# A change to a kernel

A Trainium2 kernel in raw Bass. Each change is traced through the code before it is run; then its result is given, and at the end why.

## The inputs

From the reference program:

~~~python
kernel_name = 'mk_decoder_preln_d1_seqx_r4_251c52'
~~~

The reference program's inputs, by name, type and shape:

~~~text
x: float32 [4, 1024, 256]
ctx_1024: float32 [4, 77, 256]
L0_attn_qkv_w: float32 [768, 256]
L0_attn_qkv_b: float32 [768]
L0_attn_proj_w: float32 [256, 256]
L0_attn_proj_b: float32 [256]
L0_xattn_Wk: float32 [256, 256]
L0_xattn_Wv: float32 [256, 256]
L0_xattn_bv: float32 [256]
L0_xattn_Wq: float32 [256, 256]
L0_xattn_bq: float32 [256]
L0_xattn_Wo: float32 [256, 256]
L0_xattn_bo: float32 [256]
L0_ffn_norm_weight: float32 [256]
L0_ffn_router_w: float32 [8, 256]
L0_ffn_router_b: float32 [8]
L0_ffn_fc1_w: float32 [8, 1024, 256]
L0_ffn_fc1_b: float32 [8, 1024]
L0_ffn_fc2_w: float32 [8, 256, 1024]
L0_ffn_fc2_b: float32 [8, 256]
~~~

## The kernel

This version passes the check below. Parts that the changes do not touch are left out, as marked.

~~~python
import numpy as np
from contextlib import ExitStack
import concourse.bass as bass
from concourse import mybir
from concourse.alu_op_type import AluOpType as ALU
ACT = mybir.ActivationFunctionType
AX = mybir.AxisListType
F32 = mybir.dt.float32
BF16 = mybir.dt.bfloat16
I32 = mybir.dt.int32
F32R = mybir.dt.float32r
P = 128
B, L, C = 4, 1024, 256
T = B * L
H, D = 16, 16
SK = 77
E, FF = 8, 1024
CAP = T // E
KC = C // P
CH = 512
NT = CH // P
G = 4
NG = H // G
KT = L // P
# ... lines 25 to 28 left out
VW = 32
EPS = 1e-5
MAGIC = float(0x5F3759DF)
CW = ("wp", "wk", "wv", "wq", "wo", "wr", "bp", "bo", "nw", "br", "bv", "bq")
class Chain:
    def __init__(self, eng, sem, base):
        self.eng, self.sem, self.base, self.n = eng, sem, base, 0
    def __call__(self, ins):
        ins.then_inc(self.sem, 1)
        self.n += 1
        self.eng.wait_ge(self.sem, self.base + self.n)
def turns(eng, turn, n):
    turn(0)
    with eng.Fori(1, n) as i:
# ... lines 43 to 50 left out
def rsqrt(v, step, y, x, t):
    guess(v, step, y, x, t)
    for _ in range(3):
        newton(v, step, y, x, t)
def statistics(v, step, x, st, mv, ve, scale=1.0, eps=EPS):
    for t in range(NT):
        ins = v.bn_stats(st[:, t, :], x[:, t, :])
        if t == NT - 1:
            step(ins)
    v.memset(ve, 0.0)
    for t in range(NT):
        ins = v.bn_aggr(mv[:, t, :], st[:, t, :])
# ... lines 63 to 69 stand in the diff
        sem = lambda n: ctx.enter_context(nc.semaphore(n))
# ... lines 71 to 103 stand in the diff
        s_pa = sem("a_leading_part")
        s_pb = sem("a_trailing_part")
        s_v0 = sem("a_v_filled")
        s_dch = sem("a_dve_step")
        s_pch = sem("a_pool_step")
        block = ctx.enter_context(nc.Block())
        def after(eng, s, n):
            if n > 0:
                eng.wait_ge(s, n)
        def store_v(sp, c):
            i, h = c // 2, c % 2
            sp.dma_start(vst[i][:, NT * h:NT * h + NT, :],
                         vsb[:, h].rearrange("p t h d -> p t (h d)")).then_inc(s_vs[h], 16)
        def store_qk(sp, c):
            i, h = c // 2, c % 2
            half = slice(CH * h, CH * h + CH)
            for f in range(4):
                for m in (1, 0):
                    dst = (qst, kst)[f // 2][i][8 * (f % 2):8 * (f % 2) + 8, 16 * m:16 * m + 16, half]
                    sp.dma_start(dst, parts[:, f, m, half].bitcast(F32)).then_inc(s_qs[h], 16)
        def last_stores(sp):
# ... lines 125 to 142 stand in the diff
                if c == J - 4:
                    for h in range(2):
                        sp.wait_ge(s_vs[h], 16)
                        sp.wait_ge(s_qs[h], 128)
                    sp.wait_ge(s_clear0, 4)
                if J - 4 <= c < J - 1:
                    load_group(sp, *group0, qst, kst, vst, 0, 0, part=c - J + 4)
        @block.scalar
# ... lines 151 to 168 stand in the diff
                    after(act, s_qs[c % 2], 128 * (c // 2))
                act.wait_ge(s_rt, n + 1)
                at = slice(CH * (c % 2) + P * t, CH * (c % 2) + P * t + P)
                nc.scalar.activation(parts[:, :, 0, at], ps[:, 6 + n % 2, :].rearrange("p (f n) -> p f n", f=4),
# ... lines 173 to 194 stand in the diff
        def _(dve):
            v = nc.vector
# ... lines 197 to 229 stand in the diff
                dve.wait_ge(s_pa, n + 1)
# ... lines 231 to 255 stand in the diff
            for n, a in enumerate(group0[:2]):
# ... lines 257 to 266 stand in the diff
                    ss = sn[:, n % KT, u::2].unsqueeze(1).to_broadcast([P, 2 * H, D // 2])
# ... lines 268 to 273 stand in the diff
        def _(pe):
            mm = nc.tensor.matmul
# ... lines 276 to 281 stand in the diff
                                  is_transpose=True, start=True, stop=True)
# ... lines 283 to 295 stand in the diff
                pe.wait_ge(s_rot, n + 1)
                after(pe, s_pb, n - 1)
                for f in range(4):
                    last = mm(ps[:, 6 + q, P * f:P * f + P], rot[:, c % 2, t, P * f:P * f + P], ident[:],
                              is_transpose=True, start=True, stop=True)
# ... lines 301 to 307 stand in the diff
                    project(NT * c + t)
                    if NT * c + t >= LAG:
                        rotated(NT * c + t - LAG)
                    if t == 1 and c + 1 < J:
# ... lines 312 to 317 stand in the diff
    for r in range(2):
        g.memset(a[HR * r + RZ:HR * r + HR, :, :].bitcast(F32), 0.0).then_inc(s, 1)
        pool.wait_ge(s, n + r + 1)
def load_group(sp, q, k, v, s_ld, qst, kst, vst, b, g, part=None):
    for s in range(2):
        if part not in (None, s):
            continue
        heads = slice(G * g + s, G * g + G, 2)
        for dst, src, runs in ((q, qst, ((0, 0, 16), (16, 0, 32))), (k, kst, ((0, 0, 32), (32, 0, 16)))):
            for to, lo, n in runs:
                sp.dma_start(dst[HR * s + to:HR * s + to + n, :, :].bitcast(F32),
                             src[b][heads][:, lo:lo + n, :].rearrange("h r n -> r h n")).then_inc(s_ld, 16)
    if part in (None, 2):
# ... lines 331 to 340 stand in the diff
    for n in ("b1", "b2", "w1", "w2"):
        if wait:
            wait(n)
        if n == "w1":
            sp.dma_start(ew[n][:], wts[n][e].rearrange("(k p) f -> p k f", p=P)).then_inc(s_ew[n], 16)
        elif n == "w2":
            sp.dma_start(ew[n][:], wts[n][e].rearrange("(f p) c -> p f c", p=P)).then_inc(s_ew[n], 16)
        elif n == "b1":
            sp.dma_start(ew[n][:, x], wts[n][e]).then_inc(s_ew[n][x], 16)
        else:
            sp.dma_start(ew[n][:, x], wts[n][e].partition_broadcast(P)).then_inc(s_ew[n][x], 16)
class Tail:
    def __init__(self, sb, sem, ost, dsum):
        self.ost, self.dsum = ost, dsum
        self.osb, self.rb, self.att = [sb(n, [P, 2, CH]) for n in ("b_out", "b_rec_spread", "b_att")]
        self.sT, self.rT = [sb(n, [P, 2, D]) for n in ("b_sums", "b_rec")]
# ... lines 357 to 359 left out
    def sums(self, sp, n, x):
        sp.wait_ge(self.s_oe, n + 1)
        for j in range(G):
            sp.dma_start(self.sT[VW * j:VW * j + VW, x, :], self.osb[VW * j + D:VW * j + D + 1, x, :])\
# ... lines 364 to 367 left out
    def spread(self, sp, n, x):
        sp.wait_ge(self.s_rec, n + 1)
        sp.dma_start(self.dsum[x].rearrange("j (p c) -> (j p) c", c=D), self.rT[:, x, :]).then_inc(self.s_ro, 16)
        sp.wait_ge(self.s_ro, 16 * n + 16)
        for j in range(G):
            sp.dma_start(self.rb[VW * j:VW * j + D, x, :], self.dsum[x][j:j + 1, :].to_broadcast([D, CH]))\
                .then_inc(self.s_rb, 16)
    def scale(self, pool, g, n, x, done):
# ... lines 376 to 385 left out
def attend(nc, ps, ident, group0, s_clear0, stores, last_stores, tail, cw, s_cw, wts, qst, kst, vst):
    ctx = ExitStack()
    with ctx:
        sb = lambda n, s, d=F32: ctx.enter_context(nc.sbuf_tensor(n, s, d))
        sem = lambda n: ctx.enter_context(nc.semaphore(n))
        two = lambda n: [sem(f"{n}0"), sem(f"{n}1")]
# ... lines 392 to 403 left out
        s_clear = [s_clear0] + [sem(f"b_pad_cleared{g}") for g in range(1, NG)]
        s_one = [sem(f"b_minus_rows_in{g}") for g in range(NG)]
        s_zero = sem("b_max_cleared")
        s_ld = [group0[3]] + [sem(f"b_loaded{g}") for g in range(1, NG)]
# ... lines 408 to 461 left out
        def _(sp):
            def rows(g, h):
# ... lines 464 to 469 left out
            def ones(g):
                sp.wait_ge(s_clear[g], 4)
                for s in range(2):
                    sp.dma_start(ks[g][HR * s + RS:HR * s + HR, :, :].bitcast(F32)
                                 .rearrange("r p (h c) -> r (p h) c", c=CH),
                                 minus[:].unsqueeze(1).to_broadcast([2, 2 * L // CH, CH])).then_inc(s_one[g], 16)
# ... lines 476 to 482 left out
            def body(i, first, last):
                n = before(i, first)
                for hg in range(NH):
# ... lines 486 to 493 left out
                    if not (last and hg == NH - 1):
                        sp.wait_ge(s_ra, n["rows"] + hg + 1)
# ... lines 496 to 505 left out
        def _(act):
            def take(m, x):
                act.wait_ge(s_pv, KT * (m + 1))
                if not (isinstance(m, int) and m < 2):
                    act.wait_ge(s_att, m - 1)
                nc.scalar.activation(osb[:, x, :], ps[:, PV, :], ACT.Copy).then_inc(s_oe, 1)
            def body(i, first, last):
                for hg in range(NH):
                    for kt in range(KT):
# ... lines 515 to 517 left out
                        for u in range(2):
# ... lines 519 to 521 left out
                            nc.scalar.activation(pr[:, S % NP, u], ps[:, 2 * u:2 * u + 2, :], ACT.Exp,
                                                 scale=D ** -0.5).then_inc(s_ex[u], 1)
# ... lines 524 to 526 left out
        def _(pool):
            g_ = nc.gpsimd
            def load(b, g):
                load_group(pool, qs[g], ks[g], vs[g], s_ld[g] if g else s_again, qst, kst, vst, b, g)
            g_.memset(minus[:], -1.0).then_inc(s_minus, 1)
            pool.wait_ge(s_minus, 1)
            for h in range(2):
                pool.wait_ge(stores[2][h], 16 * (B - 1))
                pool.wait_ge(stores[3][h], 128 * (B - 1))
# ... lines 536 to 566 left out
        def _(dve):
# ... lines 568 to 577 left out
            def rows(n, m, last):
# ... lines 579 to 582 left out
                v.tensor_tensor(mT[:, 1, :], rows_, mT[:, 0, :].bitcast(F32), ALU.subtract).then_inc(s_ra, 1)
# ... lines 584 to 609 left out
        def _(pe):
            def free(n, items, m):
                if m >= NR:
# ... lines 613 to 615 left out
                    else:
                        pe.wait_ge(s_ra, n["rows"] + count(lead, "rows"))
                elif "items" in n:
                    pe.wait_ge(s_mr, n["max"])
                    pe.wait_ge(s_ra, n["rows"])
            def maxima(k, n, items, m, last):
# ... lines 622 to 627 left out
                nc.tensor.matmul(ps[:, bank(last), :], qs[g][stack, p, at:at + P],
                                 ks[g][stack, p, CH * kh:CH * kh + CH], start=True, stop=True).then_inc(s_mm, 1)
            def rows(hg, n, items, m, last):
# ... lines 631 to 702 left out
def cross_attend(nc, ps, ident, tail, cw, s_w, ew, s_ew, sums, s_sum, lg, x, ost, wts, out, xrow):
    ctx = ExitStack()
    with ctx:
        sb = lambda n, s, d=F32: ctx.enter_context(nc.sbuf_tensor(n, s, d))
        sem = lambda n: ctx.enter_context(nc.semaphore(n))
        two = lambda n: [sem(f"{n}0"), sem(f"{n}1")]
        wp, wk, wv, wq, wo, wr, bp, bo, nw, br, bv, bq = [cw[n] for n in CW]
        J = 2 * B
        NS = J + 2
# ... lines 712 to 715 left out
        ones = sb("c_ones", [P, P])
# ... lines 717 to 730 left out
        xn = sb("c_xn", [P, 2, NT, C])
        z = sb("c_z", [P, 2, NT, C])
        attT = sb("c_attT", [P, 2, KC, CH])
        xnT = sb("c_xnT", [P, KC, CH])
        pT = sb("c_probsT", [SK, CH])
        st = sb("c_st", [P, 2 * NT, 6])
        mv = sb("c_mv", [P, NS, 2 * NT, 2])
        ve, rs, nm = [sb(f"c_{n}", [P, NS, 2 * NT]) for n in ("ve", "rs", "nm")]
        tm = sb("c_tm", [P, 2 * NT])
# ... lines 740 to 777 left out
        def after(eng, s, n):
            if n > 0:
                eng.wait_ge(s, n)
        @block.sync
        def _(sp):
            def load(j):
                b, q = j // 2, j % 2
                after(sp, s_m1, 2 * j - 2)
                if j == J - 2:
                    for h in range(2):
                        sp.wait_ge(tail.s_os[h], 16 * G * B * NG)
                sp.dma_start(attT[:, q], ost[b][q].rearrange("k p n -> p k n")).then_inc(s_at[q], 16)
                after(sp, s_xb, j - 1)
                sp.dma_start(xs[:, q], x[b, q].rearrange("t p c -> p t c")).then_inc(s_xi[q], 16)
            sp.dma_start(cT[:], wts["ctxT"]).then_inc(s_cx, 16)
            load(0)
            load(1)
            tail.sums(sp, LAST, 1)
            tail.spread(sp, LAST, 1)
            load_expert(sp, ew, s_ew, wts, 0, 0)
            for n in range(2):
                sp.dma_start(sums[n][:], wts[("blk", "low")[n]]).then_inc(s_sum, 16)
            tail.store(sp, LAST, B - 1, NG - 1, 1)
            for s in range(NS + 1):
                if s + 2 < J:
                    load(s + 2)
# ... lines 804 to 814 left out
        @block.scalar
        def _(act):
            copy = lambda o, a, **k: nc.scalar.activation(o, a, ACT.Copy, **k)
            def normalise(o, a, n, m, s):
                for t in range(NT):
                    u = NT * m + t
# ... lines 821 to 827 stand in the diff
            for e in range(KC):
                act.wait_ge(s_vp, e + 1)
                nc.scalar.activation(vp[:, e, :], ps[:, 2 + e, 0:ALLK], ACT.Identity, bias=bv[:, e:e + 1])\
                    .then_inc(s_vpe, 1)
            for k in range(KC):
                act.wait_ge(s_kq, k + 1)
                copy(kqw[:, :, k, 0:SK], ps[:, 6 + k, 0:ALLK].rearrange("p (b n) -> p b n", b=B), scale=C ** -0.5)\
# ... lines 835 to 837 left out
            copy(cb[:, :, 0:SK], ps[:, 0, 0:ALLK].rearrange("p (b n) -> p b n", b=B), scale=C ** -0.5)
            copy(csum[:], ps[:, 0, ALLK:ALLK + E]).then_inc(s_kqe, 1)
            def fold_values():
                for c in range(KC):
                    act.wait_ge(s_vt, c + 1)
                    nc.scalar.activation(voT[:, c, :], ps[:, 2 + c, 0:ALLK], ACT.Identity, bias=bo[:, c:c + 1])\
                        .then_inc(s_vte, 1)
                for g in range(2):
                    act.wait_ge(s_vo, g + 1)
                    copy(vo[:, 2 * g:2 * g + 2, :], ps[0:SK, (3, 7)[g], :].rearrange("p (b c) -> p b c", c=C))\
                        .then_inc(s_voe, 1)
                act.wait_ge(s_vo, 3)
                copy(vw[:], ps[0:SK, 2, 0:B * E].rearrange("p (b e) -> p b e", e=E)).then_inc(s_voe, 1)
            for s in range(NS + 1):
                if 0 <= s - 2 < J:
                    act.wait_ge(s_tp, s - 1)
                    copy(pT[:], ps[0:SK, 2, :]).then_inc(s_tpe, 1)
                if 0 <= s - 1 < J:
                    j = s - 1
                    act.wait_ge(s_st, s)
                    normalise(xn[:, j % 2], x1[:, j % 3], j, 0, s_na)
                if 0 <= s - 1 < J:
                    act.wait_ge(s_tn, s)
                    for k in range(KC):
                        last = copy(xnT[:, k, :], ps[:, k, :])
# ... lines 863 to 865 left out
                if 0 <= s - 3:
                    j = s - 3
                    act.wait_ge(s_st, s)
                    after(act, s_sr[j % 2], 16 * (j // 2))
                    normalise(z[:, j % 2], x2[:, j % 2], j + 2, 1, s_nb)
                if 0 <= s - 1 < J:
                    j = s - 1
                    act.wait_ge(s_mx, s)
                    for t in range(NT):
                        last = nc.scalar.activation(pe_[:, j % 2, t, :], sc[:, j, t, 0:SK], ACT.Exp,
                                                    bias=mx[:, j % 2, t:t + 1])
                    last.then_inc(s_ex, 1)
        @block.gpsimd
# ... lines 879 to 885 stand in the diff
                g.tensor_tensor(xb[:, j % 2], xs[:, j % 2], bp[:].unsqueeze(1).to_broadcast([P, NT, C]), ALU.add)\
                    .then_inc(s_xb, 1)
            bias(0)
            bias(1)
            tail.scale(pool, g, LAST, 1, NG * B)
            for j in range(2, J):
                bias(j)
        @block.vector
        def _(dve):
            v = nc.vector
            chain = Chain(dve, s_ch, 0)
# ... lines 897 to 903 stand in the diff
            v.tensor_copy(kqw[:, :, :, SK:SW], wrn[:].unsqueeze(1).to_broadcast([P, B, KC, E])).then_inc(s_set, 1)
            dve.wait_ge(s_one, 1)
            for k in range(KC):
                ins = v.tensor_scalar(bqb[:, k, :], ones[:], bq[:, k:k + 1], None, ALU.mult)
            ins.then_inc(s_set, 1)
            dve.wait_ge(s_set, 4)
# ... lines 910 to 916 left out
            def moments(m, a):
                for t in range(NT):
                    ins = v.bn_stats(st[:, NT * m + t, :], a[:, t, :])
                return ins
            def probabilities(j):
                x = j % 2
                dve.wait_ge(s_ex, j + 1)
                chain(v.tensor_reduce(sm[:, x], pe_[:, x], AX.X, ALU.add))
                chain(v.reciprocal(rc[:, x], sm[:, x]))
                v.tensor_tensor(pn[:, x], pe_[:, x], rc[:, x].unsqueeze(2).to_broadcast([P, NT, SK]),
                                ALU.mult).then_inc(s_pn, 1)
            for s in range(NS):
                first, second = s < J, 0 <= s - 2
                if first:
                    dve.wait_ge(s_xb, s + 1)
                    residual(s_m1, s_m1e, s, (4, 5), xb[:, s % 2], x1[:, s % 3])
                    ins = moments(0, x1[:, s % 3])
                if second:
                    j = s - 2
                    after(dve, s_so[j % 2], 16 * (j // 2))
                    after(dve, s_nb, j - 1)
                    residual(s_m2, s_m2e, j, (3, 7), x1[:, j % 3], x2[:, j % 2])
                    ins = moments(1, x2[:, j % 2])
                chain(ins)
                u = slice(0 if first else NT, 2 * NT if second else NT)
                for t in range(u.start, u.stop):
                    ins = v.bn_aggr(mv[:, s, t, :], st[:, t, :])
                chain(ins)
# ... lines 945 to 953 left out
                if 0 <= s - 1 < J:
# ... lines 955 to 958 left out
                    v.tensor_tensor(sc[:, j, :, 0:w], ps[:, 6, 0:NT * SZ].rearrange("p (t n) -> p t n", t=NT)[:, :, 0:w],
                                    cb[:, j // 2, 0:w].unsqueeze(1).to_broadcast([P, NT, w]), ALU.add).then_inc(s_sce, 1)
                    dve.wait_ge(s_sce, s)
                    v.tensor_reduce(mx[:, j % 2], sc[:, j, :, 0:SK], AX.X, ALU.max, negate=True).then_inc(s_mx, 1)
                newton(v, chain, *root)
                if 0 <= s - 1 < J:
                    probabilities(s - 1)
                newton(v, chain, *root)
                v.scalar_tensor_tensor(nm[:, s, u], mv[:, s, u, 0], -1.0, rs[:, s, u], ALU.mult, ALU.mult)\
                    .then_inc(s_st, 1)
            dve.wait_ge(s_sc, J + 1)
            ones_, twos = slice(0, NT), slice(NT, 2 * NT)
            v.tensor_copy(sc[:, J, :, SW:SZ], ps[:, 6, 0:NT * SZ].rearrange("p (t n) -> p t n", t=NT)[:, :, SW:SZ])
            v.tensor_tensor(ru[:], ve[:, 0:J, ones_], rs[:, 0:J, ones_], ALU.mult)
            chain(v.tensor_tensor(dm[:], mv[:, 0:J, ones_, 0], mv[:, 2:NS, twos, 0], ALU.subtract))
            over = lambda a: a.unsqueeze(3).to_broadcast([P, J, NT, E])
            v.tensor_tensor(lb[:], over(dm[:]), csum[:].unsqueeze(1).unsqueeze(1).to_broadcast([P, J, NT, E]), ALU.mult)
            chain(v.tensor_tensor(la[:], sc[:, 0:J, :, SK:SW], over(ru[:]), ALU.mult))
            chain(v.tensor_tensor(lb[:], lb[:], sc[:, 1:J + 1, :, SW:SZ], ALU.add))
            chain(v.tensor_tensor(la[:], la[:], lb[:], ALU.add))
            chain(v.tensor_tensor(la[:], la[:], over(rs[:, 2:NS, twos]), ALU.mult))
            v.tensor_tensor(lg[:].rearrange("p (j t) e -> p j t e", t=NT), la[:],
                            br[:].unsqueeze(1).unsqueeze(1).to_broadcast([P, J, NT, E]), ALU.add)
        @block.tensor
        def _(pe):
            mm = nc.tensor.matmul
            def product(o, ops):
                for m, (a, b) in enumerate(ops):
                    last = mm(o, a, b, start=(m == 0), stop=(m == len(ops) - 1))
                return last
            def project(j):
                q = j % 2
                pe.wait_ge(s_at[q], 16 * (j // 2) + 16)
                for t in range(NT):
                    if t % 2 == 0:
                        after(pe, s_m1e, 2 * j - 1 + t // 2)
                    last = product(ps[:, 4 + t // 2, C * (t % 2):C * (t % 2) + C],
# ... lines 996 to 1002 stand in the diff
            project(0)
            for e in range(KC):
                product(ps[:, 2 + e, 0:ALLK], [(wv[:, k, P * e:P * e + P], cT[:, k, :]) for k in range(KC)])\
                    .then_inc(s_vp, 1)
            pe.wait_ge(s_kpe, KC)
            for c in range(KC):
                product(ps[:, 6 + c, 0:ALLK], [(wq[:, k, P * c:P * c + P], kp[:, k, :]) for k in range(KC)])\
# ... lines 1010 to 1012 left out
            product(ps[:, 0, ALLK:ALLK + E], [(ones[:], wrn[:, k, :]) for k in range(KC)]).then_inc(s_kq, 1)
            def fold_values():
                pe.wait_ge(s_vpe, KC)
                for c in range(KC):
                    product(ps[:, 2 + c, 0:ALLK], [(wo[:, k, P * c:P * c + P], vp[:, k, :]) for k in range(KC)])\
                        .then_inc(s_vt, 1)
                pe.wait_ge(s_vte, KC)
                for b in range(B):
                    for c in range(KC):
                        last = mm(ps[0:SK, (3, 7)[b // 2], C * (b % 2) + P * c:C * (b % 2) + P * c + P],
                                  voT[:, c, SK * b:SK * b + SK], ident[:], is_transpose=True, start=True, stop=True)
# ... lines 1024 to 1029 left out
            for s in range(NS):
                if 0 <= s - 2 < J:
                    pe.wait_ge(s_pn, s - 1)
                    after(pe, s_tpe, s - 2)
                    for t in range(NT):
                        last = mm(ps[0:SK, 2, P * t:P * t + P], pn[:, s % 2, t, :], ident[:],
# ... lines 1036 to 1038 left out
                if 0 <= s - 2 < J:
                    j = s - 2
                    pe.wait_ge(s_tpe, s - 1)
                    for t in range(NT):
                        if t % 2 == 0:
                            after(pe, s_m2e, 2 * j - 1 + t // 2)
# ... lines 1045 to 1079 left out
def experts(nc, ps, ident, ew, s_w, sums, s_in, lg, nw, xrow, wts, out):
    ctx = ExitStack()
    with ctx:
        sb = lambda n, s, d=F32: ctx.enter_context(nc.sbuf_tensor(n, s, d))
        sem = lambda n: ctx.enter_context(nc.semaphore(n))
        two = lambda n: [sem(f"{n}0"), sem(f"{n}1")]
        NTT = T // P
# ... lines 1087 to 1115 left out
        one = sb("d_one", [P, 2 * P], BF16)
# ... lines 1117 to 1134 left out
        wr = sb("d_wr", [P, E * NTT])
# ... lines 1136 to 1147 left out
        xh, xl = [sb(f"e_xT{n}", [P, KC, CAP], F32R) for n in ("h", "l")]
# ... lines 1149 to 1180 left out
        s_xh = sem("e_xT_leading_ready")
# ... lines 1182 to 1198 left out
        def _(sp):
            def turn(i):
                for x in range(2):
# ... lines 1202 to 1208 left out
                    load_expert(sp, ew, s_w, wts, n + 1, 1 - x, lambda kind: waits[kind]())
# ... lines 1210 to 1214 left out
        def _(act):
# ... lines 1216 to 1219 left out
            def split_w1(n):
                act.wait_ge(s_w["w1"], 16 * n + 16)
# ... lines 1222 to 1226 left out
            def split_w2(n, x, last):
                act.wait_ge(s_w["w2"], 16 * n + 16)
                if not (isinstance(n, int) and n < 2):
                    act.wait_ge(s_f2, 2 * n - 2)
                nc.scalar.activation(w2h[:, x], w2[:], ACT.Copy).then_inc(s_w2h, 1)
            def rows(n):
# ... lines 1233 to 1235 left out
                last.then_inc(s_xh, 1)
# ... lines 1237 to 1239 left out
            def body(i, last):
                for x in range(2):
                    n = 2 * i + x
                    act.wait_ge(s_w["b1"][x], 16 * i + 16)
                    if not (isinstance(n, int) and n == 0):
                        act.wait_ge(s_f2, 2 * n)
                    for f in range(FT):
# ... lines 1247 to 1250 left out
                        nc.scalar.activation(hf[:, f % NH, :], ps[:, UP[f % len(UP)], :], ACT.Gelu,
                                             bias=b1[:, x, f:f + 1]).then_inc(s_h, 1)
# ... lines 1253 to 1294 left out
        def _(dve):
# ... lines 1296 to 1308 left out
            v.tensor_tensor(z[:], lg[:], mx[:].unsqueeze(2).to_broadcast([P, NTT, E]), ALU.subtract).then_inc(s_z, 1)
# ... lines 1310 to 1435 left out
            def rows(n):
                dve.wait_ge(s_xh, n + 1)
# ... lines 1438 to 1450 left out
            def body(i, last):
                for x in range(2):
# ... lines 1453 to 1457 left out
                    for f in range(FT):
                        dve.wait_ge(s_h, FT * n + f + 1)
                        v.tensor_tensor(hl[:, f, :], hf[:, f % NH, :], hh[:, f, :], ALU.subtract).then_inc(s_hl, 1)
                        if start and f == 0:
                            dve.wait_ge(s_w2h, 1)
                            v.tensor_tensor(w2l[:, 0], w2[:], w2h[:, 0], ALU.subtract).then_inc(s_w2l, 1)
# ... lines 1464 to 1483 left out
                    dve.wait_ge(s_w["b2"][x], 16 * i + 16)
                    for h in range(2):
                        dve.wait_ge(s_f2, 2 * n + h + 1)
                        dve.wait_ge(s_y, CT * n)
                        v.tensor_tensor(yb[:, 2 * h:2 * h + 2, :],
                                        ps[:, 5 + h, :].rearrange("p (t c) -> p t c", c=C),
                                        b2[:, x, :].unsqueeze(1).to_broadcast([P, 2, C]), ALU.add).then_inc(s_yb, 1)
                        if more and h == 0:
                            dve.wait_ge(s_w2h, n + 2)
                            v.tensor_tensor(w2l[:, 1 - x], w2[:], w2h[:, 1 - x], ALU.subtract).then_inc(s_w2l, 1)
# ... lines 1494 to 1496 left out
        def _(pe):
            mm = nc.tensor.matmul
# ... lines 1499 to 1505 left out
            for k in range(BITS // 2):
                pe.wait_ge(s_cnt, k + 1)
                mm(ps[:, 1, 0:3], blkb[:], cnt[:], start=True, stop=True).then_inc(s_tot, 1)
            pe.wait_ge(s_tie, 1)
            mm(ps[:, 1, 4:5], blkb[:], above[:], start=True, stop=True)
            mm(ps[:, 1, 6:7], lowb[:], run[:, 2 * P - 1:2 * P], start=True, stop=True).then_inc(s_tit, 1)
            pe.wait_ge(s_sel, 1)
            mm(ps[:, 1, 8:9], lowb[:], run[:, 2 * P - 1:2 * P], start=True, stop=True).then_inc(s_set, 1)
# ... lines 1514 to 1534 left out
            def rows(i, x):
# ... lines 1536 to 1550 left out
            def body(i, last):
                for x in range(2):
# ... lines 1553 to 1556 left out
                    for f in range(FT):
# ... lines 1558 to 1560 left out
                        product(ps[:, UP[f % len(UP)], :], [(a[:, k, units], b[:, k, :]) for k in range(KC)
                                                      for a, b in ((w1h, xh), (w1h, xl), (w1l, xh))]).then_inc(s_f1, 1)
# ... lines 1563 to 1575 left out
                    for h in range(2):
                        if not (isinstance(n, int) and n == 0):
                            pe.wait_ge(s_yb, 2 * n + h - 1)
                        for t in range(2):
                            if h == 1 and t == 1 and more:
                                if x == 0:
                                    rows(i, 1)
                                else:
                                    rows(i + 1, 0)
                            tokens = slice(P * (2 * h + t), P * (2 * h + t) + P)
# ... lines 1586 to 1593 left out
_INS = ["x", "ctx_1024", "L0_attn_qkv_w", "L0_attn_qkv_b", "L0_attn_proj_w", "L0_attn_proj_b", "L0_xattn_Wk",
# ... lines 1595 to 1597 left out
def program(nc, a, out):
    scratch = lambda n, s, d=F32: nc.dram_tensor(n, s, d).ap()
    qst = scratch("q_stacks", (B, H, 32, L))
    kst = scratch("k_stacks", (B, H, 32, L))
    vst = scratch("v_tiles", (B, P, KT, H * VW))
    ost = scratch("attended", (B, 2, KC, P, CH))
    dsum = scratch("reciprocals", (2, G, CH))
    xrow = scratch("rows", (B, 2, NT, P, C))
    tiles = "(b h t p) c -> b h t p c"
    x5 = a["x"].rearrange(tiles, b=B, h=2, t=NT)
    out5 = out.rearrange(tiles, b=B, h=2, t=NT)
    shapes = {"wr": [P, KC, E], "br": [P, E], "bv": [P, KC], "bq": [P, KC], "bo": [P, KC], "nw": [P, KC], "bp": [P, C]}
    shapes.update({n: [P, KC, C] for n in ("wp", "wk", "wv", "wq", "wo")})
    with ExitStack() as ctx:
        hold = lambda n, s, d=F32, c=ctx: c.enter_context(nc.sbuf_tensor(n, s, d))
        signal = lambda n: ctx.enter_context(nc.semaphore(n))
        ps = ctx.enter_context(nc.psum_tensor("banks", [P, 8, 512], F32))
        ident = hold("ident", [P, P])
        cw = {n: hold(f"c_{n}", shapes[n]) for n in CW}
        s_id, s_ld0, s_cw, s_sum = [signal(n) for n in ("ident_in", "group0_loaded", "c_weights_in", "sums_in")]
        s_ew = {n: signal(f"e_{n}_in") for n in ("w1", "w2")}
        s_ew.update({n: [signal(f"e_{n}_in{x}") for x in range(2)] for n in ("b1", "b2")})
        tail = Tail(hold, signal, ost, dsum)
        with ExitStack() as early:
            group0 = (hold("b_q0", [P, 2, L], F32R, early), hold("b_k0", [P, 2, L], F32R, early),
                      hold("b_v0", [P, KT, G, VW], F32, early), s_ld0)
# ... lines 1624 to 1631 stand in the diff
        ew = {"w1": hold("e_w1", [P, KC, FF]), "w2": hold("e_w2", [P, FF // P, C]),
              "b1": hold("e_b1", [P, 2, FF // P]), "b2": hold("e_b2", [P, 2, C])}
        cross_attend(nc, ps, ident, tail, cw, s_cw, ew, s_ew, sums, s_sum, lg, x5, ost, a, out5, xrow)
        experts(nc, ps, ident, ew, s_ew, sums, s_sum, lg, cw["nw"], xrow.rearrange("b h t p c -> (b h t p) c"), a, out)
def kernel(**inputs):
    import concourse.bacc as bacc
    from concourse.bass_utils import run_bass_kernel_spmd
    v = {n: np.asarray(inputs[n]) for n in _INS}
    pieces = lambda m: m.reshape(KC, P, m.shape[-1]).transpose(1, 0, 2)
    inv = (np.float32(1.0) / np.float32(10000.0) ** (np.arange(0, D, 2, dtype=np.float32) / np.float32(D))).astype(np.float32)
    ang = np.arange(L, dtype=np.float32)[:, None] * inv[None, :]
    ang = np.concatenate([ang, ang], axis=-1)
    sign = np.where(np.arange(D) % 2 == 0, -1.0, 1.0)
    table = lambda m: m.astype(np.float32).reshape(KT, P, D).transpose(1, 0, 2)
    e16 = np.arange(P) // 16
# ... lines 1647 to 1653 stand in the diff
        "low": (same & (np.arange(P)[:, None] < np.arange(P)[None, :])).astype(np.float32),
        "ctxT": v["ctx_1024"].transpose(2, 0, 1).reshape(KC, P, B * SK).transpose(1, 0, 2),
        "wp": v["L0_attn_proj_w"].T, "bp": v["L0_attn_proj_b"],
        "wk": v["L0_xattn_Wk"].T, "wv": v["L0_xattn_Wv"].T, "wq": v["L0_xattn_Wq"], "wo": v["L0_xattn_Wo"].T,
        "bv": v["L0_xattn_bv"].reshape(KC, P).T, "bq": v["L0_xattn_bq"].reshape(KC, P).T, "bo": v["L0_xattn_bo"].reshape(KC, P).T,
        "nw": v["L0_ffn_norm_weight"].reshape(KC, P).T, "wr": v["L0_ffn_router_w"].T, "br": v["L0_ffn_router_b"],
        "w1": v["L0_ffn_fc1_w"].transpose(0, 2, 1), "w2": v["L0_ffn_fc2_w"].transpose(0, 2, 1),
        "b1": v["L0_ffn_fc1_b"].reshape(E, FF // P, P).transpose(0, 2, 1), "b2": v["L0_ffn_fc2_b"],
# ... lines 1662 to 1668 left out
    out = nc.dram_tensor("out_x", (T, C), F32, kind="ExternalOutput").ap()
    program(nc, a, out)
    r = run_bass_kernel_spmd(nc, [feeds], core_ids=[0])
    return r.results[0]["out_x"].reshape(B, L, C)
~~~

## The check

Each version is built for the chip and then run in the instruction-level simulator with its race detector on. The run must end, and the outputs must be finite and agree with the reference within bounds. A version can fail by a data race, a semaphore race, a deadlock, NaN or inf, wrong values, a read of memory that it has not written, or a refusal by the build. The simulator fills memory that was never written with NaN and refuses most reads of bytes that still belong to an earlier tile. The race detector takes semaphore waits and drains, with what follows from them, as order. Queue order serves between TensorE's matmuls and transposes, except in the row-tile case below; on another engine it does not order a compute instruction's write after an earlier compute instruction's read, whatever the distance. It also counts as data races, when nothing orders them, two engines on one PSUM bank and 32-partition quadrant, reads included; two matmuls from different row tiles of one tiling mode into one bank and quadrant; and two Pool instructions in which different Q7 cores both read or both write the same 16 partitions, the cores being counted from each operand's start partition. A wait on an engine's compute instruction covers its earlier compute instructions. Most reads of SBUF or PSUM bytes last written under another tensor's name are refused, padding included.

## Change 1, to the kernel above

~~~diff
--- before.py
+++ after.py
@@ -63,7 +63,7 @@
         if t == NT - 1:
             step(ins)
     step(v.tensor_scalar(ve, mv[:, :, 1], scale, eps, ALU.mult, ALU.add))
-def project_qkv(nc, ps, ident, s_id, group0, s_clear0, stores, x, wqkv, bqkv, cos, sin, ident_in, qst, kst, vst):
+def project_qkv(nc, ps, ident, s_id, group0, s_clear0, stores, cw, x, wts, qst, kst, vst):
     ctx = ExitStack()
     with ctx:
         sb = lambda n, s, d=F32: ctx.enter_context(nc.sbuf_tensor(n, s, d))
@@ -71,33 +71,44 @@
         two = lambda n: [sem(f"{n}0"), sem(f"{n}1")]
         J = 2 * B
         LAG = 3
+        NX = 4
         w = sb("a_w", [P, KC, 3 * C])
-        bias = sb("a_bias", [P, 3 * C])
+        wh, wl = [sb(f"a_w_{n}", [P, KC, 3 * C], F32R) for n in ("leading", "trailing")]
+        bias = sb("a_bias", [2, 2 * C])
+        bh = sb("a_bias_leading", [2, 2 * C], F32R)
+        rows = sb("a_bias_rows", [2, 2 * C], F32R)
+        sign = sb("a_bias_sign", [2, 1])
+        ones = sb("a_ones", [P, P], F32R)
+        bv = sb("a_bias_v", [P, KC])
+        bvb = sb("a_bias_v_spread", [P, KC, P])
         cs = sb("a_cos", [P, KT, D])
         sn = sb("a_sin", [P, KT, D])
-        xin = sb("a_x", [P, 2, NT, C])
+        xin = sb("a_x", [P, NX, NT, C])
         st = sb("a_st", [P, 2, NT, 6])
-        mv = sb("a_mv", [P, 2, NT, 2])
-        ve = sb("a_ve", [P, 2, NT])
-        rs = sb("a_rs", [P, 2, NT])
-        tm = sb("a_tm", [P, 2, NT])
-        nm = sb("a_nm", [P, 2, NT])
+        mv = sb("a_mv", [P, NX, NT, 2])
+        ve, rs, tm, nm = [sb(f"a_{n}", [P, NX, NT]) for n in ("ve", "rs", "tm", "nm")]
         xn = sb("a_xn", [P, 2, NT, C])
-        xnT = sb("a_xnT", [P, 2, KC, CH])
+        xh, xl = [sb(f"a_xnT_{n}", [P, 2, KC, CH], F32R) for n in ("leading", "trailing")]
         qk = sb("a_qk", [P, 2, 2 * C])
         t1 = sb("a_t1", [P, 2, 2 * C])
         t2 = sb("a_t2", [P, 2, 2 * C])
         rot = sb("a_rot", [P, 2, NT, 2 * C])
         parts, vsb, s_vs, s_qs = stores
         s_w = sem("a_weights_in")
-        s_x = two("a_x_in")
+        s_tab = sem("a_tables_in")
+        s_wp = sem("a_next_weights_in")
+        s_x = [sem(f"a_x_in{n}") for n in range(NX)]
+        s_wh, s_wl = sem("a_weights_leading"), sem("a_weights_trailing")
+        s_bias = sem("a_bias_step")
+        s_bp = sem("a_bias_v_product")
         s_stat = sem("a_stats_ready")
         s_xn = sem("a_xn_ready")
         s_xT = sem("a_xn_transposed")
+        s_xh = sem("a_xnT_leading_ready")
         s_xe = sem("a_xnT_ready")
         s_qk = sem("a_qkv_product")
-        s_qke = sem("a_qkv_taken")
-        s_qb = sem("a_qk_biased")
+        s_qc = sem("a_qk_copied")
+        s_vc = sem("a_v_copied")
         s_t1 = sem("a_cos_part")
         s_rot = sem("a_rotated")
         s_rt = sem("a_rot_transposed")
@@ -125,18 +136,23 @@
             store_v(sp, J - 1)
             store_qk(sp, J - 1)
         def load(eng, c):
-            eng.dma_start(xin[:, c % 2], x[c // 2, c % 2].rearrange("t p c -> p t c")).then_inc(s_x[c % 2], 16)
+            eng.dma_start(xin[:, c % NX], x[c // 2, c % 2].rearrange("t p c -> p t c")).then_inc(s_x[c % NX], 16)
         @block.sync
         def _(sp):
             load(sp, 0)
-            sp.dma_start(ident[:], ident_in).then_inc(s_id, 16)
+            sp.dma_start(w[:], wts["wqkv"]).then_inc(s_w, 16)
+            sp.dma_start(ident[:], wts["ident"]).then_inc(s_id, 16)
             load(sp, 1)
-            sp.dma_start(w[:], wqkv).then_inc(s_w, 16)
-            sp.dma_start(bias[:], bqkv.partition_broadcast(P)).then_inc(s_w, 16)
-            sp.dma_start(cs[:], cos).then_inc(s_w, 16)
-            sp.dma_start(sn[:], sin).then_inc(s_w, 16)
+            sp.dma_start(bias[:], wts["bqkv"][0:2 * C].partition_broadcast(2)).then_inc(s_tab, 16)
+            sp.dma_start(cs[:], wts["cos"]).then_inc(s_tab, 16)
+            sp.dma_start(sn[:], wts["sin"]).then_inc(s_tab, 16)
+            load(sp, 2)
+            load(sp, 3)
+            sp.dma_start(cw["wp"][:], wts["wp"].rearrange("(k p) n -> p k n", p=P)).then_inc(s_wp, 16)
+            sp.dma_start(cw["bp"][:], wts["bp"].partition_broadcast(P)).then_inc(s_wp, 16)
+            sp.dma_start(bv[:], wts["bvqkv"]).then_inc(s_wp, 16)
             for c in range(1, J):
-                sp.wait_ge(s_qke, NT * c)
+                sp.wait_ge(s_vc, NT * c)
                 store_v(sp, c - 1)
                 sp.wait_ge(s_pb, NT * c)
                 store_qk(sp, c - 1)
@@ -151,18 +167,28 @@
         def _(act):
             def normalise(c):
                 h = c % 2
-                act.wait_ge(s_stat, c + 1)
+                act.wait_ge(s_stat, c + 1 if c < 2 else 2 + c // 2)
                 after(act, s_xT, c - 1)
                 for t in range(NT):
-                    last = nc.scalar.activation(xn[:, h, t, :], xin[:, h, t, :], ACT.Identity,
-                                                bias=nm[:, h, t:t + 1], scale=rs[:, h, t:t + 1])
+                    last = nc.scalar.activation(xn[:, h, t, :], xin[:, c % NX, t, :], ACT.Identity,
+                                                bias=nm[:, c % NX, t:t + 1], scale=rs[:, c % NX, t:t + 1])
                 last.then_inc(s_xn, 1)
             def take(c):
                 act.wait_ge(s_xT, c + 1)
                 after(act, s_qk, NT * c - NT)
                 for k in range(KC):
-                    last = nc.scalar.activation(xnT[:, c % 2, k, :], ps[:, k, :], ACT.Copy)
-                last.then_inc(s_xe, 1)
+                    last = nc.scalar.activation(xh[:, c % 2, k, :], ps[:, k, :], ACT.Copy)
+                last.then_inc(s_xh, 1)
+            def copy(n):
+                c, t, q = n // NT, n % NT, n % 2
+                act.wait_ge(s_qk, n + 1)
+                after(act, s_rot, n - 1)
+                nc.scalar.activation(qk[:, q, :], ps[:, 2 + q, :], ACT.Copy).then_inc(s_qc, 1)
+                if t == 0:
+                    act.wait_ge(s_v0, 2)
+                    after(act, s_vs[c % 2], 16 * (c // 2))
+                nc.scalar.activation(vsb[:, c % 2, t, :, 0:D], ps[:, 4 + q, 0:C].rearrange("p (h d) -> p h d", d=D),
+                                     ACT.Copy).then_inc(s_vc, 1)
             def split(n):
                 c, t = n // NT, n % NT
                 if t == 0:
@@ -173,22 +199,25 @@
                                      ACT.Copy).then_inc(s_pa, 1)
             def refill(c):
                 if c < J:
-                    act.wait_ge(s_xn, c - 1)
+                    act.wait_ge(s_xn, c - NX + 1)
                     load(act, c)
+            act.wait_ge(s_w, 16)
+            nc.scalar.activation(wh[:], w[:], ACT.Copy).then_inc(s_wh, 1)
             normalise(0)
-            refill(2)
+            refill(NX)
             take(0)
             normalise(1)
-            refill(3)
+            refill(NX + 1)
             for c in range(J):
                 for t in range(NT):
+                    copy(NT * c + t)
                     if NT * c + t >= LAG:
                         split(NT * c + t - LAG)
                     if t == 1 and c + 1 < J:
                         take(c + 1)
                 if c + 2 < J:
                     normalise(c + 2)
-                    refill(c + 4)
+                    refill(c + 2 + NX)
             for n in range(NT * J - LAG, NT * J):
                 split(n)
         @block.vector
@@ -197,33 +226,31 @@
             chain = Chain(dve, s_dch, 0)
             def moments(c):
                 h = c % 2
-                dve.wait_ge(s_x[h], 16 * (c // 2) + 16)
-                after(dve, s_xn, c - 1)
+                dve.wait_ge(s_x[c % NX], 16 * (c // NX) + 16)
                 for t in range(NT):
-                    ins = v.bn_stats(st[:, h, t, :], xin[:, h, t, :])
+                    ins = v.bn_stats(st[:, h, t, :], xin[:, c % NX, t, :])
                 chain(ins)
                 for t in range(NT):
-                    ins = v.bn_aggr(mv[:, h, t, :], st[:, h, t, :])
+                    ins = v.bn_aggr(mv[:, c % NX, t, :], st[:, h, t, :])
                 chain(ins)
-            def spread(c):
-                h = c % 2
-                chain(v.tensor_scalar(ve[:, h], mv[:, h, :, 1], 1.0, EPS, ALU.mult, ALU.add))
-                rsqrt(v, chain, rs[:, h], ve[:, h], tm[:, h])
-                v.scalar_tensor_tensor(nm[:, h], mv[:, h, :, 0], -1.0, rs[:, h], ALU.mult, ALU.mult).then_inc(s_stat, 1)
+            def spread(c, n):
+                u = slice(c % NX, c % NX + n)
+                after(dve, s_xn, c - NX + n)
+                chain(v.tensor_scalar(ve[:, u], mv[:, u, :, 1], 1.0, EPS, ALU.mult, ALU.add))
+                rsqrt(v, chain, rs[:, u], ve[:, u], tm[:, u])
+                v.scalar_tensor_tensor(nm[:, u], mv[:, u, :, 0], -1.0, rs[:, u], ALU.mult, ALU.mult).then_inc(s_stat, 1)
+            def trailing(c):
+                dve.wait_ge(s_xh, c + 1)
+                for k in range(KC):
+                    last = v.tensor_tensor(xl[:, c % 2, k, :], ps[:, k, :], xh[:, c % 2, k, :].bitcast(F32), ALU.subtract)
+                last.then_inc(s_xe, 1)
             def rotate(n):
                 c, t, q = n // NT, n % NT, n % 2
-                h = c % 2
                 dve.wait_ge(s_qk, n + 1)
                 after(dve, s_rot, n - 1)
-                if t == 0:
-                    after(dve, s_vs[h], 16 * (c // 2))
-                v.tensor_tensor(qk[:, q, :], ps[:, 2 + q, :], bias[:, 0:2 * C], ALU.add).then_inc(s_qb, 1)
-                v.tensor_tensor(vsb[:, h, t, :, 0:D], ps[:, 4 + q, 0:C].rearrange("p (h d) -> p h d", d=D),
-                                bias[:, 2 * C:3 * C].rearrange("p (h d) -> p h d", d=D), ALU.add).then_inc(s_qke, 1)
-                dve.wait_ge(s_qb, n + 1)
                 v.tensor_tensor(t1[:, q, :].rearrange("p (h d) -> p h d", d=D),
-                                qk[:, q, :].rearrange("p (h d) -> p h d", d=D),
-                                cs[:, 4 * h + t, :].unsqueeze(1).to_broadcast([P, 2 * H, D]), ALU.mult)\
+                                ps[:, 2 + q, :].rearrange("p (h d) -> p h d", d=D),
+                                cs[:, n % KT, :].unsqueeze(1).to_broadcast([P, 2 * H, D]), ALU.mult)\
                     .then_inc(s_t1, 1)
             def split(n):
                 c, t = n // NT, n % NT
@@ -231,25 +258,42 @@
                 at = slice(CH * (c % 2) + P * t, CH * (c % 2) + P * t + P)
                 v.tensor_tensor(parts[:, :, 1, at], ps[:, 6 + n % 2, :].rearrange("p (f n) -> p f n", f=4),
                                 parts[:, :, 0, at], ALU.subtract).then_inc(s_pb, 1)
-            for c in range(2):
-                moments(c)
-                spread(c)
+            moments(0)
+            spread(0, 1)
+            moments(1)
+            spread(1, 1)
+            v.memset(ones[:].bitcast(F32), 1.0)
+            v.memset(sign[:], -1.0).then_inc(s_bias, 1)
+            dve.wait_ge(s_bias, 1)
+            v.memset(sign[0:1], 0.0)
+            dve.wait_ge(s_tab, 48)
+            v.tensor_copy(bh[:], bias[:]).then_inc(s_bias, 1)
+            dve.wait_ge(s_bias, 2)
+            v.scalar_tensor_tensor(rows[:], bh[:].bitcast(F32), sign[:, 0:1], bias[:], ALU.mult, ALU.add).then_inc(s_bias, 1)
+            trailing(0)
             v.memset(vsb[:], 0.0).then_inc(s_v0, 1)
             dve.wait_ge(s_v0, 1)
             v.memset(vsb[:, :, :, :, D:D + 1], 1.0).then_inc(s_v0, 1)
-            dve.wait_ge(s_v0, 2)
-            dve.wait_ge(s_w, 64)
             for c in range(J):
                 for t in range(NT):
                     rotate(NT * c + t)
                     if NT * c + t >= LAG:
                         split(NT * c + t - LAG)
-                    if t == 1 and c + 2 < J:
-                        moments(c + 2)
-                    if t == 2 and c + 2 < J:
-                        spread(c + 2)
+                    if t == 2 and c + 1 < J:
+                        trailing(c + 1)
+                    if c % 2 == 0 and c + 2 < J:
+                        if t in (0, 1):
+                            moments(c + 2 + t)
+                        if t == 1:
+                            spread(c + 2, 2)
+            dve.wait_ge(s_wp, 48)
+            for k in range(KC):
+                last = v.tensor_scalar(bvb[:, k, :], ones[:].bitcast(F32), bv[:, k:k + 1], None, ALU.mult)
+            last.then_inc(s_bias, 1)
             for n in range(NT * J - LAG, NT * J):
                 split(n)
+            dve.wait_ge(s_bp, 1)
+            v.tensor_tensor(cw["bp"][:], ps[:, 2, 0:C], cw["bp"][:], ALU.add)
         @block.gpsimd
         def _(pool):
             g = nc.gpsimd
@@ -257,10 +301,13 @@
                 if n:
                     pool.wait_ge(s_stat, 2)
                 clear_pad(g, pool, a, s_clear0, 2 * n)
-            pool.wait_ge(s_w, 64)
+                if n == 0:
+                    pool.wait_ge(s_wh, 1)
+                    g.tensor_tensor(wl[:], w[:], wh[:].bitcast(F32), ALU.subtract).then_inc(s_wl, 1)
+            pool.wait_ge(s_tab, 48)
             for n in range(NT * J):
                 c, t, q = n // NT, n % NT, n % 2
-                pool.wait_ge(s_t1, n + 1)
+                pool.wait_ge(s_qc, n + 1)
                 src = qk[:, q, :].rearrange("p (h j u) -> p h j u", j=D // 2, u=2)
                 dst = t2[:, q, :].rearrange("p (h j u) -> p h j u", j=D // 2, u=2)
                 for u in range(2):
@@ -268,6 +315,7 @@
                     ins = g.tensor_tensor(dst[:, :, :, u], src[:, :, :, 1 - u], ss, ALU.mult)
                 ins.then_inc(s_pch, 1)
                 pool.wait_ge(s_pch, n + 1)
+                pool.wait_ge(s_t1, n + 1)
                 after(pool, s_rt, n - 2 * NT + 1)
                 g.tensor_tensor(rot[:, c % 2, t, :], t1[:, q, :], t2[:, q, :], ALU.add).then_inc(s_rot, 1)
         @block.tensor
@@ -276,6 +324,7 @@
             def transposes(c):
                 pe.wait_ge(s_xn, c + 1)
                 after(pe, s_xe, c)
+                after(pe, s_xh, c)
                 for k in range(KC):
                     for t in range(NT):
                         last = mm(ps[:, k, P * t:P * t + P], xn[:, c % 2, t, P * k:P * k + P], ident[:],
@@ -283,13 +332,15 @@
                 last.then_inc(s_xT, 1)
             def project(n):
                 c, t, q = n // NT, n % NT, n % 2
-                after(pe, s_qke, n - 1)
-                for k in range(KC):
-                    mm(ps[:, 2 + q, :], xnT[:, c % 2, k, P * t:P * t + P], w[:, k, 0:2 * C],
-                       start=(k == 0), stop=(k == KC - 1))
-                for k in range(KC):
-                    last = mm(ps[:, 4 + q, 0:C], xnT[:, c % 2, k, P * t:P * t + P], w[:, k, 2 * C:3 * C],
-                              start=(k == 0), stop=(k == KC - 1))
+                after(pe, s_vc, n - 1)
+                after(pe, s_t1, n - 1)
+                h, l = [a[:, c % 2, :, P * t:P * t + P] for a in (xh, xl)]
+                products = [(a[:, k, :], m, k) for k in range(KC) for a, m in ((h, wh), (h, wl), (l, wh))]
+                mm(ps[:, 2 + q, :], ones[0:2, :], rows[:], start=True, stop=False)
+                for m, (a, b, k) in enumerate(products):
+                    mm(ps[:, 2 + q, :], a, b[:, k, 0:2 * C], start=False, stop=(m == len(products) - 1))
+                for m, (a, b, k) in enumerate(products):
+                    last = mm(ps[:, 4 + q, 0:C], a, b[:, k, 2 * C:3 * C], start=(m == 0), stop=(m == len(products) - 1))
                 last.then_inc(s_qk, 1)
             def rotated(n):
                 c, t, q = n // NT, n % NT, n % 2
@@ -301,7 +352,9 @@
                 last.then_inc(s_rt, 1)
             pe.wait_ge(s_id, 16)
             transposes(0)
-            pe.wait_ge(s_w, 64)
+            pe.wait_ge(s_wl, 1)
+            pe.wait_ge(s_wh, 1)
+            pe.wait_ge(s_bias, 3)
             for c in range(J):
                 pe.wait_ge(s_xe, c + 1)
                 for t in range(NT):
@@ -312,6 +365,12 @@
                         transposes(c + 1)
             for n in range(NT * J - LAG, NT * J):
                 rotated(n)
+            pe.wait_ge(s_bias, 4)
+            pe.wait_ge(s_t1, NT * J)
+            pe.wait_ge(s_qc, NT * J)
+            for k in range(KC):
+                last = mm(ps[:, 2, 0:C], bvb[:, k, :], cw["wp"][:, k, :], start=(k == 0), stop=(k == KC - 1))
+            last.then_inc(s_bp, 1)
     return last_stores
 LD = 9 * 16
 def clear_pad(g, pool, a, s, n):
@@ -331,10 +390,9 @@
         sp.dma_start(v[:].rearrange("p t h d -> p t (h d)"),
                      vst[b][:, :, G * VW * g:G * VW * g + G * VW]).then_inc(s_ld, 16)
 def load_context_weights(sp, cw, s_cw, wts):
-    for n in ("wp", "wk", "wv", "wq", "wo", "wr"):
+    for n in ("wk", "wv", "wq", "wo", "wr"):
         sp.dma_start(cw[n][:], wts[n].rearrange("(k p) n -> p k n", p=P)).then_inc(s_cw, 16)
-    for n in ("bp", "br"):
-        sp.dma_start(cw[n][:], wts[n].partition_broadcast(P)).then_inc(s_cw, 16)
+    sp.dma_start(cw["br"][:], wts["br"].partition_broadcast(P)).then_inc(s_cw, 16)
     for n in ("bv", "bq", "bo", "nw"):
         sp.dma_start(cw[n][:], wts[n]).then_inc(s_cw, 16)
 def load_expert(sp, ew, s_ew, wts, e, x, wait=None):
@@ -821,7 +879,7 @@
                     last = nc.scalar.activation(o[:, t, :], a[:, t, :], ACT.Identity,
                                                 bias=nm[:, n, u:u + 1], scale=rs[:, n, u:u + 1])
                 last.then_inc(s, 1)
-            act.wait_ge(s_w, 12 * 16)
+            act.wait_ge(s_w, 10 * 16)
             for e in range(KC):
                 act.wait_ge(s_kp, e + 1)
                 copy(kp[:, e, :], ps[:, e, 0:ALLK]).then_inc(s_kpe, 1)
@@ -879,7 +937,7 @@
         def _(pool):
             g = nc.gpsimd
             g.memset(ones[:], 1.0).then_inc(s_one, 1)
-            pool.wait_ge(s_w, 12 * 16)
+            pool.wait_ge(s_w, 10 * 16)
             def bias(j):
                 pool.wait_ge(s_xi[j % 2], 16 * (j // 2) + 16)
                 after(pool, s_m1e, 2 * j - 2)
@@ -897,7 +955,7 @@
             v.memset(cb[:], 0.0).then_inc(s_set, 1)
             v.memset(eps[:, 0], EPS)
             v.memset(eps[:, 1], EPS * EPS).then_inc(s_set, 1)
-            dve.wait_ge(s_w, 12 * 16)
+            dve.wait_ge(s_w, 10 * 16)
             for k in range(KC):
                 ins = v.tensor_scalar(wrn[:, k, :], wr[:, k, :], nw[:, k:k + 1], None, ALU.mult)
             chain(ins)
@@ -996,7 +1054,7 @@
                                    [(attT[:, q, k, P * t:P * t + P], wp[:, k, :]) for k in range(KC)])
                     if t % 2:
                         last.then_inc(s_m1, 1)
-            pe.wait_ge(s_w, 12 * 16)
+            pe.wait_ge(s_w, 10 * 16)
             pe.wait_ge(s_cx, 16)
             for e in range(KC):
                 product(ps[:, e, 0:ALLK], [(wk[:, k, P * e:P * e + P], cT[:, k, :]) for k in range(KC)]).then_inc(s_kp, 1)
@@ -1624,8 +1682,7 @@
             s_clear0 = signal("group0_pad_cleared")
             stores = (hold("a_parts", [P, 4, 2, L], F32R, early), hold("a_v", [P, 2, NT, H, VW], F32, early),
                       [signal(f"a_v_stored{h}") for h in range(2)], [signal(f"a_qk_stored{h}") for h in range(2)])
-            last_stores = project_qkv(nc, ps, ident, s_id, group0, s_clear0, stores, x5, a["wqkv"], a["bqkv"], a["cos"], a["sin"], a["ident"],
-                        qst, kst, vst)
+            last_stores = project_qkv(nc, ps, ident, s_id, group0, s_clear0, stores, cw, x5, a, qst, kst, vst)
             attend(nc, ps, ident, group0, s_clear0, stores, last_stores, tail, cw, s_cw, a, qst, kst, vst)
         lg = hold("logits", [P, T // P, E])
         sums = [hold(n, [P, P]) for n in ("same_expert", "same_expert_before")]
@@ -1647,7 +1704,7 @@
     same = e16[:, None] == e16[None, :]
     arrays = {
         "x": v["x"].reshape(T, C),
-        "wqkv": pieces(v["L0_attn_qkv_w"].T), "bqkv": v["L0_attn_qkv_b"],
+        "wqkv": pieces(v["L0_attn_qkv_w"].T), "bqkv": v["L0_attn_qkv_b"], "bvqkv": v["L0_attn_qkv_b"][2 * C:].reshape(KC, P).T,
         "cos": table(np.cos(ang.astype(np.float64))), "sin": table(np.sin(ang.astype(np.float64)) * sign),
         "ident": np.eye(P, dtype=np.float32),
         "blk": same.astype(np.float32),
~~~

### Trace

1. The hunks, in order.
- Signature: takes `cw`, `wts`.
- Buffers: new `wh`, `wl`, `xh`, `xl`, `bh`, `rows`, `ones` (F32R), `sign`, `bv`, `bvb`; `xin`, `mv`, `ve`, `rs`, `tm`, `nm` get `NX = 4` slots. New semaphores `s_tab`, `s_wp`, `s_wh`, `s_wl`, `s_bias`, `s_bp`, `s_xh`, `s_qc`, `s_vc`; `s_qke`, `s_qb` go.
- Sync: loads reordered; `wp`, `bp`, `bv` on `s_wp`; `store_v` waits on `s_vc`.
- ScalarE: new `s_stat` count; `take` writes `xh`; new `copy(n)` reads banks 2+q and 4+q; `wh` copy; refills at depth 4.
- VectorE: `moments`/`spread` on four slots; `trailing` reads banks 0, 1; `rotate` reads bank 2+q directly; bias rows; `bvb`; final add into `cw["bp"]`.
- Pool: `wl = w - wh`; waits `s_qc`, then `s_t1`.
- TensorE: bias matmul plus six products into bank 2+q, six into 4+q; final product into bank 2.
- `load_context_weights` drops two DMAs; four waits go from 12·16 to 10·16.
- Call site and the host array `bvqkv`.

2. Counts of loads. `load_context_weights` now issues 5 + 1 + 4 = 10 DMAs, 160, matching `10 * 16`. `s_w` has one DMA (wait 16), `s_tab` three (wait 48), `s_wp` three (wait 48). Each wait is the full total.

3. Space. Per partition `wh`, `wl` add 2 × 6144 B, `xin` grows by 8192 B, the `xh`/`xl` pair by 8192 B, the bias pieces roughly cancel the old 3072 B plus about 4.6 KiB. The growth is near 33 KiB. The held tensors are about 18.5 KiB (`ident`, `cw`, tail about 12 KiB more), `group0` 8+8+4 KiB, `parts` 32 KiB, `vsb` 16 KiB, the local tensors about 85 KiB: about 185 KiB, under 208 KiB.

4. `s_stat`. VectorE increments: `spread(0,1)` → 1, `spread(1,1)` → 2, then `spread(2,2)`, `spread(4,2)`, `spread(6,2)` at c = 0, 2, 4 → 3, 4, 5. `normalise(c)` waits `2 + c // 2`: c = 2, 3 → 3; c = 4, 5 → 4; c = 6, 7 → 5. The counts match. `spread(4,2)` rewrites slots 0:2 after `after(dve, s_xn, 4 - 4 + 2)` = 2, so both readers are done; `spread(6,2)` waits 4 for slots 2:4.

5. `xin` refill. `refill(4)` waits `s_xn >= 1`; `normalise(0)` came after `s_stat >= 1`, which follows `bn_stats` of slot 0. `refill(6)` at c = 0 waits `s_xn >= 3`, after `normalise(2)`. `moments(6)` waits `s_x[2] >= 32`, its second load. `s_x[0]` gets its second increment only after VectorE's wait for 16, through `s_stat` and `s_xn`. This closes.

6. Banks 0, 1. `take(c)` reads them on ScalarE, then `s_xh`; `trailing(c)` reads them after `dve.wait_ge(s_xh, c + 1)`; `transposes(c)` rewrites them after `s_xe >= c` and `s_xh >= c`. The three engines are serial. Is `xl` slot reuse covered? `trailing(c+1)` follows `take(c+1)`, which waits `s_qk >= NT*c`, covering chunk c−1's products, the last readers of that slot.

7. Bank 2+q. `project(n)` increments `s_qk`. ScalarE `copy(n)`: `act.wait_ge(s_qk, n + 1)`, `after(act, s_rot, n - 1)`, then reads `ps[:, 2 + q, :]`. VectorE `rotate(n)`: `dve.wait_ge(s_qk, n + 1)`, `after(dve, s_rot, n - 1)`, then reads `ps[:, 2 + q, :]`. The removed `dve.wait_ge(s_qb, n + 1)` has no replacement on `s_qc`. Does any earlier wait order the two reads?
- n = 0, bank 2: before `rotate(0)` VectorE's last wait on ScalarE is `s_xh >= 1` in `trailing(0)`, which covers `take(0)`; `copy(0)` comes later. Before `copy(0)` ScalarE's waits are `s_w`, `s_stat >= 2`, `s_qk >= 1`, `s_xT`, `s_xn`. `s_qk >= 1` implies `s_xe >= 1` and `s_bias >= 3`, all VectorE work ahead of `rotate(0)`. The wait on `s_v0` sits after the bank 2 read and covers only VectorE work ahead of `rotate(0)`. Both `after` calls are skipped, as n − 1 < 0.
- n = 5, bank 3: both wait `s_qk >= 6` and `s_rot >= 4`, which covers tiles 0 to 3. VectorE's `split(1)` waited `s_pa >= 2`, ScalarE's `split(1)`, which stands before `copy(5)`. No order.
- n = 31, bank 3: the same two waits, the same gap.
One increment releases both engines onto the same bank and all four quadrants. The Trainium skill, "PSUM — Partial Sum Buffer", states that two engines on one bank and quadrant collide even when both only read. The check counts this as a data race, and it is unordered on every schedule from n = 0.

8. Bias rows, earlier in VectorE's order. `v.memset(sign[:], -1.0)` is waited on through `s_bias >= 1`. `v.memset(sign[0:1], 0.0)` carries no increment, but the following `tensor_copy(bh...)` increments `s_bias` to 2, and the wait on it covers earlier VectorE instructions. So `scalar_tensor_tensor` reads `sign` in order. Row 0 gets `bias`, row 1 gets `bias - bh`. All operands start at partition 0. The `ones` memset precedes, covered by `pe.wait_ge(s_bias, 3)`.

9. Legality. `ones` is declared F32R and memset through `.bitcast(F32)`, as `clear_pad` does for the matmul stacks. The bias matmul contracts over 2 partitions at row 0 and is followed by full 128-row matmuls into the same bank; it is one tile at the origin, so no second row tile of its mode shares the bank. Whether the builder accepts a 2-row F32R operand, the Trainium skill does not say. `start=True` on it clears the whole bank's bits and it writes all 512 columns, so the six products add. `trailing` and `rotate` take one PSUM input each. Pool touches SBUF only.

10. Remaining order. `project(n)` rewrites banks 2+q and 4+q after `s_vc >= n-1` (covers both reads of `copy(n-2)`) and `s_t1 >= n-1`. `qk[:, q]` is rewritten after `s_rot >= n-1`. `copy` at t = 0 waits `s_v0 >= 2` and `s_vs`. Pool's `wl` waits `s_wh`, which follows `s_w`. The final product into bank 2 waits `s_t1` and `s_qc` at 32; the add into `cw["bp"]` waits `s_bp`, and follows `s_wp >= 48`. Pool lines 257 to 266 are partly left out. No wait cycle turned up: `normalise(2)` needs `spread(2,2)` at c = 0, t = 1, which needs only tiles 0, 1.

11. Values. `bvb[:, k, :]` spreads the v bias so the product gives bias·`wp` on every partition, valid because attention weights sum to one. Rows 0 and 1 sum to the bias only if row 0 rounds as `bh` did; the error is otherwise small, and it would show only at the final comparison.

12. Weighing. The certain fault is step 7: ScalarE `copy(0)` and VectorE `rotate(0)` read bank 2 with nothing between them, met at the first tile. A build refusal of the small F32R operands would come earlier but nothing printed shows one. The version is expected to fail by a PSUM bank data race.

Verdict before the run: it fails with a data race (chance of passing: 3 in 100).

### Result

The version failed with a data race.

~~~text
RaceCondition: Serialization hazard (Pool instruction with Q7 core 2 writing SBUF partitions 32-47 then Pool instruction with Q7 core 0 writing SBUF partitions 32-47): the earlier instruction is Pool instruction #8 and engine Pool is only synchronized with Pool instructions through #6 when the current instruction issues; two Q7 cores both reading, or both writing, the same 16 SBUF partitions at the same time can corrupt data and hang the Pool engine (seen on trn2 hardware). Make the Pool engine wait for the earlier instruction's completion before it issues the current one.
Earlier instruction:
I-875 :  PL TensorTensor wait:S[a_weights_leading]>=1 out=[dt.float32r@a_w_trailing_set:[[1536, 128], [1, 1536]]] in=[dt.float32@a_w_set:[[1536, 128], [1, 1536]], dt.float32@a_w_leading_set:[[1536, 128], [1, 1536]]] op=AluOpType.subtract  update:S[a_weights_trailing]++1
Current instruction:
I-877 :  PL Memset wait:S[a_stats_ready]>=2 out=[dt.float32@b_k0_set+65536:[[2048, 32], [1, 2048]]] mode=Const constant=0  update:S[group0_pad_cleared]++1
~~~

## Trying a fix

The earlier instruction is `g.tensor_tensor(wl[:], ...)`: it starts at partition 0, so core 2 writes partitions 32-47. The current one is the memset of `b_k0` in the second `clear_pad`: offset 65536 over row 2048 is partition 32, so core 0 writes 32-47. Between them Pool waits only for `s_stat`, which says nothing of Pool #8. The added subtraction set it off; `clear_pad` waits for its own memsets. Pool must wait for `s_wl` directly behind the subtraction, which covers whatever follows. Step 7 already named another missing wait: `copy(n)` and `rotate(n)` both read bank 2+q after `s_qk`. There `rotate(n)` should wait for `s_qc`, since ScalarE's copy itself waited for `s_qk`; holding ScalarE back instead would delay the copy that Pool needs.

~~~diff
--- before.py
+++ after.py
@@ -247,5 +247,5 @@
             def rotate(n):
                 c, t, q = n // NT, n % NT, n % 2
-                dve.wait_ge(s_qk, n + 1)
+                dve.wait_ge(s_qc, n + 1)
                 after(dve, s_rot, n - 1)
                 v.tensor_tensor(t1[:, q, :].rearrange("p (h d) -> p h d", d=D),
@@ -305,4 +305,5 @@
                     pool.wait_ge(s_wh, 1)
                     g.tensor_tensor(wl[:], w[:], wh[:].bitcast(F32), ALU.subtract).then_inc(s_wl, 1)
+                    pool.wait_ge(s_wl, 1)
             pool.wait_ge(s_tab, 48)
             for n in range(NT * J):
~~~

The wait for `s_wl` completes the subtraction before the memset on another core. The wait for `s_qc` puts VectorE's read of bank 2+q behind ScalarE's and still implies `s_qk`. `copy(n)` needs only `s_rot >= n - 1`, so neither wait closes a cycle. No count or space changes. The remaining risk is a fault hidden behind the first, in left-out lines or in the two-row bias product and its values; the printed orders otherwise hold. Chance of passing: 83 in 100.

The patched version passed the check.

The run confirms the two waits together; neither ran alone, so the bank 2+q wait is not proven by itself, and the patched version was not run on a chip. The patch cures the fault. It gives up overlap that the check forbids: of the subtraction with the memset behind it, and of `rotate(n)` with the read of the same bank by `copy(n)`. The try's words that `copy(n)` needs only `s_rot >= n - 1` are false: it also waits for `s_qk`, and at t = 0 for `s_v0` and, from c = 2 on, `s_vs`. No cycle follows: `project(n)` needs `s_t1` only through `rotate(n - 2)`, the memsets stand ahead of `rotate(0)`, and the awaited stores belong to chunk c - 2. The subtraction could instead move behind the loop over `group0[:2]`, as Pool's next instructions start at partition 0.

## Why change 1 failed

The deciding rule comes from the check: different Q7 cores must not both write the same 16 partitions unordered, even in different tensors. In the passing kernel each `clear_pad` memset was followed by `pool.wait_ge(s, n + r + 1)`, so nothing was in flight.

The message says the hazard can corrupt data and hang the Pool engine, as seen on trn2 hardware. The Trainium skill, "GPSIMD Engine Reference", confirms that consecutive Pool instructions are no barrier between cores.

The trace in hindsight. The verdict was right in kind, but by a different cause: step 7 decided it with the bank 2+q read collision, a second fault by the check's rule that no run reported and that the patched version removes through `s_qc`. Step 10 checked only the wait before the `wl` subtraction and skipped its Pool successor, the `clear_pad` memset. Its remark that Pool lines 257 to 266 are partly left out is false: the diff prints all ten. Step 12 is wrong to call step 7 the one certain fault and to expect "a PSUM bank data race": the Pool pair was unordered too, and it is the one reported. Step 3's total rested on estimates, and its "about 85 KiB" for the local tensors is false: the printed ones sum to about 95 KiB. Its held tensors are off as well: the printed `ident`, `cw` and tail tensors sum to about 24 KiB together. The total of the printed tensors still stays under 208 KiB. Step 11 rested on a guess about rounding. The build accepted the 2-row F32R operands and the space, settling steps 3 and 9; the patched version settles step 11 in the simulator only.

To carry over. When an instruction is inserted into a Pool stream, compare the start partitions of its operands with those of the Pool instructions before and after it. Where different Q7 cores would both read or both write the same 16 partitions, check that some wait of Pool's, direct or through another engine, or an explicit drain covers the earlier instruction, even if the tensors differ.
